# Batched graph attention and graph convolution with two residual layer norms

A Trainium2 kernel in Tile, and a series of changes to it. Each change is traced through the code, then its result is given.

`fast_kernel` walks 32 batches in software-pipelined units: `scores`, `attend` and `residual` of one batch run among `project` of the next batch and `aggregate` and `convolve` of earlier ones. The 512-wide projections and the convolution are Winograd-style products of seven blocks, held in seven-block `xT` and `yT` tiles, and the adjacency product uses a `high` and a `low` float32r part. A verdict over `sums`, `inverses` and `inexact` sends inputs outside the fast path's bounds to `general_kernel`. Tiles wait for slots of their tag and for eight PSUM banks, and under `tc.manual_schedule()` each engine takes its instructions in the order of the code. The Trainium skill's page "PSUM — Partial Sum Buffer" states that ScalarE, VectorE and GpSimd queues are strict FIFO and that matmuls start and complete in program order, so a wait at the head of a queue holds everything behind it.

## The reference

~~~python
import numpy as np
import jax
import jax.numpy as jnp
def _softmax(x, axis=-1):
    return jax.nn.softmax(x, axis=axis)
def _gelu(x):
    return jax.nn.gelu(x, approximate=True)
def _silu(x):
    return jax.nn.silu(x)
def _sigmoid(x):
    return jax.nn.sigmoid(x)
def _layernorm(x, axis=-1, eps=1e-5):
    m = jnp.mean(x, axis=axis, keepdims=True)
    v = jnp.var(x, axis=axis, keepdims=True)
    return (x - m) / jnp.sqrt(v + eps)
def _scatter_add(tgt, idx, src, axis=0):
    return tgt.at[idx].add(src)
def _segment_sum(src, seg, n):
    return jax.ops.segment_sum(src, seg, n)
kernel_name = 'mk_adj_resnorm_d2_adj_512_b98d68'
def setup_inputs(seed: int = 0):
    np.random.seed(seed)
    _w = jnp.asarray
    def _rec_inputs():
        import jax
        import jax.numpy as jnp
        _gk = jax.random.key(seed)
        x = -0.0002928 + 1 * jax.random.normal(jax.random.fold_in(_gk, 1), (32, 512, 512), jnp.float32)
        _a = jax.random.bernoulli(jax.random.fold_in(_gk, 2), 0.0625, (512, 512))
        _a = jnp.logical_or(_a, jnp.swapaxes(_a, -1, -2))
        _a = jnp.logical_or(_a, jnp.eye(512, dtype=bool))
        _af = _a.astype(jnp.float32)
        adj = _af
        return x, adj
    x, adj = _rec_inputs()
    def _L0_gnn_setup():
        import jax, jax.numpy as jnp
        import numpy as np
        B, N, D = (4, 2048, 512)
        H, HD = (8, 64)
        key = jax.random.key(seed)
        ks = jax.random.split(key, 6)
        x = jax.random.normal(ks[0], (B, N, D), dtype=jnp.float32)
        adj = (jax.random.uniform(ks[1], (N, N)) < 0.1).astype(jnp.float32)
        adj = jnp.maximum(adj, jnp.eye(N, dtype=jnp.float32))
        s = 0.02
        Wq = jax.random.normal(ks[2], (D, H * HD), dtype=jnp.float32) * s
        Wk = jax.random.normal(ks[3], (D, H * HD), dtype=jnp.float32) * s
        Wv = jax.random.normal(ks[4], (D, H * HD), dtype=jnp.float32) * s
        bq = jnp.zeros((H * HD,), dtype=jnp.float32)
        bk = jnp.zeros((H * HD,), dtype=jnp.float32)
        bv = jnp.zeros((H * HD,), dtype=jnp.float32)
        return {'x': x, 'adj': adj, 'Wq': Wq, 'bq': bq, 'Wk': Wk, 'bk': bk, 'Wv': Wv, 'bv': bv}
    _L0_gnn_all = _L0_gnn_setup()
    _L0_gnn_in = {k: v for k, v in _L0_gnn_all.items() if k in ('Wq', 'bq', 'Wk', 'bk', 'Wv', 'bv', )}
    del _L0_gnn_all
    def _L1_gnn_setup():
        import jax, jax.numpy as jnp
        import numpy as np
        B, N, D, O = (8, 4096, 512, 512)
        key = jax.random.key(seed)
        k1, k2, k3, k4 = jax.random.split(key, 4)
        x = jax.random.normal(k1, (B, N, D), dtype=jnp.float32)
        adj = jax.random.uniform(k2, (N, N), dtype=jnp.float32)
        weight = jax.random.normal(k3, (D, O), dtype=jnp.float32) * 0.02
        bias = jax.random.normal(k4, (O,), dtype=jnp.float32) * 0.02
        return {'x': x, 'adj': adj, 'weight': weight, 'bias': bias}
    _L1_gnn_all = _L1_gnn_setup()
    _L1_gnn_in = {k: v for k, v in _L1_gnn_all.items() if k in ('weight', 'bias', )}
    del _L1_gnn_all
    return {
        "x": x,
        "adj": adj,
        "L0_gnn_Wq": _L0_gnn_in["Wq"],
        "L0_gnn_bq": _L0_gnn_in["bq"],
        "L0_gnn_Wk": _L0_gnn_in["Wk"],
        "L0_gnn_bk": _L0_gnn_in["bk"],
        "L0_gnn_Wv": _L0_gnn_in["Wv"],
        "L0_gnn_bv": _L0_gnn_in["bv"],
        "L1_gnn_weight": _L1_gnn_in["weight"],
        "L1_gnn_bias": _L1_gnn_in["bias"],
    }
def reference(x, adj, L0_gnn_Wq, L0_gnn_bq, L0_gnn_Wk, L0_gnn_bk, L0_gnn_Wv, L0_gnn_bv, L1_gnn_weight, L1_gnn_bias):
    import jax
    import jax.numpy as jnp
    def _L0_gnn_ref(x, adj, Wq, bq, Wk, bk, Wv, bv):
        import jax, jax.numpy as jnp
        import numpy as np
        B, N, D = (4, 2048, 512)
        H, HD = (8, 64)
        b, n, _ = x.shape
        q = (x @ Wq + bq).reshape(b, n, H, HD)
        k = (x @ Wk + bk).reshape(b, n, H, HD)
        v = (x @ Wv + bv).reshape(b, n, H, HD)
        scores = jnp.einsum('bihd,bjhd->bhij', q, k) / jnp.sqrt(jnp.float32(HD))
        mask = jnp.where(adj == 0, jnp.float32(-1000000000.0), jnp.float32(0.0))
        scores = scores + mask[None, None, :, :]
        weights = jax.nn.softmax(scores, axis=-1)
        out = jnp.einsum('bhij,bjhd->bihd', weights, v)
        return out.reshape(b, n, H * HD)
    def _L1_gnn_ref(x, adj, weight, bias):
        import jax, jax.numpy as jnp
        import numpy as np
        B, N, D, O = (8, 4096, 512, 512)
        y = jnp.einsum('nm,bmd->bnd', adj, x)
        out = jnp.einsum('bnd,do->bno', y, weight) + bias
        return out
    x = _layernorm(x + _L0_gnn_ref(x, adj, L0_gnn_Wq, L0_gnn_bq, L0_gnn_Wk, L0_gnn_bk, L0_gnn_Wv, L0_gnn_bv), axis=-1)
    x = _layernorm(x + _L1_gnn_ref(x, adj, L1_gnn_weight, L1_gnn_bias), axis=-1)
    return x
~~~

## The kernel

This version passes the check below.

~~~python
from contextlib import ExitStack
import concourse.bass as bass
import concourse.tile as tile
from concourse import mybir
from concourse.masks import make_identity
from concourse._compat import with_exitstack
FP = mybir.dt.float32
FR = mybir.dt.float32r
I32 = mybir.dt.int32
U8 = mybir.dt.uint8
AF = mybir.ActivationFunctionType
ALU = mybir.AluOpType
AX = mybir.AxisListType
EPS = 1e-5
NEG = -1.0e9
P = 128
HD = 64
FACTORS = {1: ("A11", "B11"), 2: ("A12", "B21"), 3: ("S4", "B22"), 4: ("A22", "T4"),
           5: ("S1", "T1"), 6: ("S2", "T2"), 7: ("S3", "T3")}
ORDER = (1, 5, 6, 7, 2, 3, 4)
A_AT = {"A11": 0, "A12": 1, "A21": 2, "S3": 2, "A22": 3, "S1": 4, "S2": 5, "S4": 6}
B_AT = {"B11": 0, "B21": 1, "B12": 2, "T3": 2, "B22": 3, "T1": 4, "T2": 5, "T4": 6}
SQ = 32
XIN = 4
GROUP = 4
BOUND = 1.0e20
def load_row(nc, pool, v, name):
    t = pool.tile([P, v.shape[0]], FP, name=name)
    nc.sync.dma_start(t, bass.AP(tensor=v.tensor, offset=v.offset, ap=[[0, P], [1, v.shape[0]]]))
    return t
def load_col(nc, pool, v, name):
    t = pool.tile([P, v.shape[0] // P], FP, name=name)
    nc.sync.dma_start(t, v.rearrange("(c p) -> p c", p=P))
    return t
def load_weight(pool, w, name, queue):
    t = pool.tile([P, w.shape[0] // P, w.shape[1]], FP, name=name)
    queue.dma_start(t, w.rearrange("(c p) f -> p c f", p=P))
    return t
@with_exitstack
def general_kernel(ctx: ExitStack, tc, x, adj, Wq, bq, Wk, bk, Wv, bv, W1, b1, out):
    nc = tc.nc
    B, N, D = x.shape
    H = Wq.shape[1] // HD
    NB, DB = N // P, D // P
    root = float(HD) ** 0.5
    consts = ctx.enter_context(tc.tile_pool(name="g_consts", bufs=1))
    work = ctx.enter_context(tc.tile_pool(name="g_work", bufs=1))
    psum = ctx.enter_context(tc.tile_pool(name="g_psum", bufs=1, space=bass.MemoryType.PSUM))
    ident = consts.tile([P, P], FP, name="g_ident")
    make_identity(nc, ident)
    eps = consts.tile([P, 1], FP, name="g_eps")
    nc.gpsimd.memset(eps, EPS)
    wq = load_weight(consts, Wq, "g_wq", nc.scalar)
    wk = load_weight(consts, Wk, "g_wk", nc.sync)
    wv = load_weight(consts, Wv, "g_wv", nc.scalar)
    w1 = load_weight(consts, W1, "g_w1", nc.scalar)
    bq_c = load_col(nc, consts, bq, "g_bq")
    bk_c = load_col(nc, consts, bk, "g_bk")
    bv_r = load_row(nc, consts, bv, "g_bv")
    b1_r = load_row(nc, consts, b1, "g_b1")
    adj_s = consts.tile([P, NB, N], FP, name="g_adj")
    nc.sync.dma_start(adj_s, adj.rearrange("(c p) m -> p c m", p=P))
    mask = consts.tile([P, NB, N], FP, name="g_mask")
    nc.vector.tensor_scalar(mask, adj_s, 0.0, NEG * root, op0=ALU.is_equal, op1=ALU.mult)
    def transpose(dst, src):
        for c in range(NB):
            pt = psum.tile([P, NB, P], FP, name="g_pt")
            for m in range(NB):
                nc.tensor.transpose(pt[:, m, :], src[:, c, m * P:(m + 1) * P], ident)
            nc.vector.tensor_copy(dst[:, :, c * P:(c + 1) * P], pt)
    def product(dst, left, right, bias=None, col=None):
        for r in range(NB):
            pm = psum.tile([P, N], FP, name="g_pm")
            for d in range(DB):
                nc.tensor.matmul(pm, left[:, d, r * P:(r + 1) * P], right[:, d, :],
                                 start=(d == 0), stop=(d == DB - 1))
            if bias is not None:
                nc.vector.tensor_add(dst[:, r, :], pm, bias)
            elif col is not None:
                nc.vector.tensor_scalar(dst[:, r, :], pm, col[:, r:r + 1], None, op0=ALU.add)
            else:
                nc.vector.tensor_copy(dst[:, r, :], pm)
    def norm(rows):
        stat = work.tile([P, NB, 2], FP, name="g_stat")
        for c in range(NB):
            st = work.tile([P, nc.vector.BN_STATS_DIM], FP, name="g_bnst")
            nc.vector.bn_stats(st, rows[:, c, :])
            nc.vector.bn_aggr(stat[:, c, :], st)
        rstd = work.tile([P, NB], FP, name="g_rstd")
        nc.scalar.activation(rstd, stat[:, :, 1], AF.Sqrt, bias=eps)
        nc.vector.reciprocal(rstd, rstd)
        for c in range(NB):
            nc.vector.tensor_scalar(rows[:, c, :], rows[:, c, :], stat[:, c, 0:1], rstd[:, c:c + 1],
                                    op0=ALU.subtract, op1=ALU.mult)
    adjT = consts.tile([P, NB, N], FP, name="g_adjT")
    transpose(adjT, adj_s)
    with tc.For_i(0, B, 1) as b:
        rows = work.tile([P, NB, D], FP, name="g_x")
        nc.sync.dma_start(rows, x[bass.ds(b, 1)].rearrange("o (c p) d -> p (o c) d", p=P))
        flip = work.tile([P, NB, N], FP, name="g_flip")
        transpose(flip, rows)
        q = work.tile([P, NB, N], FP, name="g_q")
        k = work.tile([P, NB, N], FP, name="g_k")
        v = work.tile([P, NB, D], FP, name="g_v")
        product(q, wq, flip, col=bq_c)
        product(k, wk, flip, col=bk_c)
        product(v, flip, wv, bias=bv_r)
        for c in range(NB):
            for h in range(H):
                lanes, hp = slice((h % 2) * HD, (h % 2 + 1) * HD), h // 2
                ps = psum.tile([P, N], FP, name="g_ps")
                nc.tensor.matmul(ps, q[lanes, hp, c * P:(c + 1) * P], k[lanes, hp, :], start=True, stop=True)
                neg = work.tile([P, N], FP, name="g_neg")
                nmax = work.tile([P, 1], FP, name="g_nmax")
                total = work.tile([P, 1], FP, name="g_sum")
                nc.vector.tensor_tensor_reduce(neg, ps, mask[:, c, :], scale=-1.0 / root, scalar=3.0e38,
                                               op0=ALU.add, op1=ALU.min, accum_out=nmax)
                e = work.tile([P, 1, N], FP, name="g_e")
                nc.scalar.activation(e[:, 0, :], neg, AF.Exp, bias=nmax, scale=-1.0, accum_out=total)
                pt = psum.tile([P, NB, P], FP, name="g_pt")
                for j in range(NB):
                    nc.tensor.transpose(pt[:, j, :], e[:, 0, j * P:(j + 1) * P], ident)
                et = work.tile([P, NB, P], FP, name="g_et")
                nc.vector.tensor_copy(et, pt)
                po = psum.tile([P, HD], FP, name="g_po")
                for j in range(NB):
                    nc.tensor.matmul(po, et[:, j, :], v[:, j, h * HD:(h + 1) * HD],
                                     start=(j == 0), stop=(j == NB - 1))
                nc.vector.reciprocal(total, total)
                att = work.tile([P, HD], FP, name="g_att")
                nc.vector.tensor_scalar(att, po, total, None, op0=ALU.mult)
                row = rows[:, c, h * HD:(h + 1) * HD]
                nc.vector.tensor_add(row, row, att)
        norm(rows)
        y = work.tile([P, NB, N], FP, name="g_flip")
        product(y, rows, adjT)
        for c in range(NB):
            nc.vector.tensor_add(rows[:, c, :], rows[:, c, :], b1_r)
        z = work.tile([P, NB, D], FP, name="g_v")
        product(z, y, w1)
        nc.vector.tensor_add(rows, rows, z)
        norm(rows)
        nc.sync.dma_start(out[bass.ds(b, 1)].rearrange("o (c p) d -> p (o c) d", p=P), rows)
def gnn_resnorm_kernel(tc, *args):
    nc = tc.nc
    with tc.tile_pool(name="verdict", bufs=1) as keep:
        verdict = keep.tile([1, 1], I32, name="verdict")
        fast_kernel(tc, verdict, *args)
        amiss = nc.values_load(verdict[0:1, 0:1], min_val=0, max_val=1,
                               skip_runtime_bounds_check_because="it is a comparison's result, 0 or 1")
        with tc.If(amiss > 0):
            general_kernel(tc, *args)
@with_exitstack
def fast_kernel(ctx: ExitStack, tc, verdict, x, adj, Wq, bq, Wk, bk, Wv, bv, W1, b1, out):
    nc = tc.nc
    B, N, D = x.shape
    H = Wq.shape[1] // HD
    HP = H // 2
    NB = N // P
    DB = D // P
    assert N == 512 and D == 512 and H * HD == D
    root = float(HD) ** 0.5
    consts = ctx.enter_context(tc.tile_pool(name="consts", bufs=1))
    work = ctx.enter_context(tc.tile_pool(name="work", bufs=2))
    psum = ctx.enter_context(tc.tile_pool(name="psum", bufs=1, space=bass.MemoryType.PSUM))
    ctx.enter_context(tc.manual_schedule())
    def bank(*shape):
        return psum.tile([P, *shape], FP, name="bank", tag="bank", bufs=8)
    X, IN = {}, {}
    half = N // 2
    def load(b):
        X[b] = work.tile([P, NB, D], FP, name="xT" if b == B - 1 > 1 else "xs", bufs=1 if b == B - 1 > 1 else 2)
        nc.sync.dma_start(X[b], x[b].rearrange("(c p) d -> p c d", p=P))
    def load_blocks(b):
        for c in range(NB):
            IN[b, c] = work.tile([P, D], FP, name="xin", bufs=XIN)
            nc.sync.dma_start(IN[b, c], x[b, c * P:(c + 1) * P, :])
    def load_squares(b):
        for d in range(DB):
            IN[b, d] = work.tile([P, N // SQ, SQ], FP, name="xin", bufs=XIN)
            for i in range(P // SQ):
                cols = x[b, :, d * P + i * SQ:d * P + (i + 1) * SQ]
                nc.sync.dma_start(IN[b, d][i * SQ:(i + 1) * SQ, :, :], cols.rearrange("(j r) f -> r j f", r=SQ))
    def load_factors(w, name):
        t = consts.tile([P, 7, 2, half], FP, name=name)
        for s in range(2):
            nc.sync.dma_start(t[:, 2 * s:2 * s + 2, :, :].rearrange("p a c f -> p (a c) f"),
                              w[:, s * half:(s + 1) * half].rearrange("(c p) f -> p c f", p=P))
        return t
    load_blocks(0)
    wq = load_factors(Wq, "wq")
    bq_c = load_col(nc, consts, bq, "bq_c")
    wk = load_factors(Wk, "wk")
    bk_c = load_col(nc, consts, bk, "bk_c")
    adj_s = work.tile([P, NB, N], FP, name="yT", bufs=1)
    nc.sync.dma_start(adj_s, adj.rearrange("(c p) m -> p c m", p=P))
    wv = load_factors(Wv, "wv")
    bv_r = load_row(nc, consts, bv, "bv_r")
    if B > 1:
        load_squares(1)
    load(0)
    w1 = load_factors(W1, "w1")
    b1_r = load_row(nc, consts, b1, "b1_r")
    if B > 1:
        load(1)
    ident = consts.tile([P, P], FP, name="ident")
    make_identity(nc, ident)
    ones = consts.tile([P, P // GROUP], FP, name="ones")
    nc.gpsimd.memset(ones, 1.0)
    eps = consts.tile([P, 1], FP, name="eps")
    nc.gpsimd.memset(eps, EPS)
    sums = consts.tile([P, B * (H // GROUP)], FP, name="sums")
    inverses = consts.tile([P, NB, GROUP], FP, name="inverses")
    nc.gpsimd.memset(inverses, 0.0)
    adjT = consts.tile([P, NB, N], FR, name="adjT")
    inexact = consts.tile([P, NB], FP, name="inexact")
    gap = consts.tile([P, NB, N], U8, name="gap")
    def adjacency(c):
        pt = bank(NB, P)
        for m in range(NB):
            nc.tensor.transpose(pt[:, m, :], adj_s[:, c, m * P:(m + 1) * P], ident)
        block = adjT[:, :, c * P:(c + 1) * P]
        nc.vector.tensor_copy(block, pt)
        cut = work.tile([P, NB, P], FP, name="attT")
        nc.vector.tensor_tensor(cut, pt, block.bitcast(FP), op=ALU.not_equal)
        nc.vector.tensor_reduce(inexact[:, c:c + 1], cut, axis=AX.XY, op=ALU.add)
        nc.vector.tensor_scalar(gap[:, :, c * P:(c + 1) * P], pt, 0.0, None, op0=ALU.is_equal)
    XT, QT, KT, V = {}, {}, {}, {}
    def sum_weights(w, n):
        b11, b21, b12, b22, t1, t2, t4 = (w[:, i, :, :] for i in range(7))
        nc.vector.tensor_sub(*((t1, b12, b11), (b12, b22, b12), (t2, b22, t1), (t4, b21, t2))[n])
    def combine(w, bias):
        for n in range(4):
            sum_weights(w, n)
        width = bias.shape[1] // 2
        nc.vector.tensor_sub(bias[:, width:], bias[:, width:], bias[:, :width])
    def combine_rows(t):
        a11, a12, a21, _, s1, s2, s4 = (t[:, i, :, :] for i in range(7))
        nc.gpsimd.tensor_sub(s2, s1, a11)
        nc.gpsimd.tensor_sub(a21, a11, a21)
        nc.gpsimd.tensor_sub(s4, a12, s2)
    def x_transpose(b, c):
        if c == 0:
            XT[b] = work.tile([P, 7, 2, half], FP, name="xT", bufs=1)
        xt = XT[b]
        pt = bank(2, 2, P)
        for d in range(DB):
            nc.tensor.transpose(pt[:, d // 2, d % 2, :], IN[b, c][:, d * P:(d + 1) * P], ident)
        below, cols = c // 2, slice(c % 2 * P, (c % 2 + 1) * P)
        nc.scalar.activation(xt[:, 2 * below:2 * below + 2, :, cols], pt, AF.Copy)
        if below:
            nc.vector.tensor_add(xt[:, A_AT["S1"], :, cols], pt[:, 1, :, :], xt[:, A_AT["A21"], :, cols])
    def turn_squares(b, d):
        if d == 0:
            XT[b] = work.tile([P, 7, 2, half], FP, name="yT" if b == 1 else "xT", bufs=1)
        xt = XT[b]
        nc.vector.transpose(xt[:, d // 2:d // 2 + 3:2, d % 2, :],
                            IN[b, d].rearrange("p j f -> p (j f)").rearrange("p (a n) -> p a n", a=2))
    def sum_rows(b):
        xt = XT[b]
        if b:
            nc.gpsimd.tensor_add(xt[:, A_AT["S1"], :, :], xt[:, A_AT["A21"], :, :], xt[:, A_AT["A22"], :, :])
        combine_rows(xt)
    def block_product(pm, t, w, i, turned=False):
        left, right = FACTORS[i]
        left, right = t[:, A_AT[left], :, :], w[:, B_AT[right], :, :]
        if turned:
            left, right = right, left
        for r in range(2):
            for d in range(2):
                nc.tensor.matmul(pm[:, r, :], left[:, d, r * P:(r + 1) * P], right[:, d, :],
                                 start=(d == 0), stop=(d == 1))
    def project(b, which, i):
        w, bias, store = {"q": (wq, bq_c, QT), "k": (wk, bk_c, KT), "v": (wv, bv_r, V)}[which]
        values = which == "v"
        if i == 1:
            store[b] = [work.tile([P, NB, half] if values else [P, 2, N], FP, name=which, bufs=3 if values else 2) for _ in range(2)]
        if values:
            c11, c12 = (t[:, 0:2, :] for t in store[b])
            c21, c22 = (t[:, 2:4, :] for t in store[b])
        else:
            c11, c12 = (t[:, :, 0:half] for t in store[b])
            c21, c22 = (t[:, :, half:] for t in store[b])
        pm = bank(2, half)
        block_product(pm, XT[b], w, i, turned=not values)
        add = nc.vector.tensor_add
        if i in (1, 5):
            out_, s = (c11, 0) if i == 1 else (c22, 1)
            if values:
                add(out_, pm, bias[:, None, s * half:(s + 1) * half].to_broadcast([P, 2, half]))
            else:
                for r in range(2):
                    nc.scalar.activation(out_[:, r, :], pm[:, r, :], AF.Identity,
                                         bias=bias[:, 2 * s + r:2 * s + r + 1])
        elif i == 6:
            add(c12, pm, c11)
        elif i == 7:
            add(c21, pm, c12)
            nc.gpsimd.tensor_add(c12, c12, c22)
            nc.gpsimd.tensor_add(c22, c22, c21)
        else:
            into = {2: c11, 3: c12, 4: c21}[i]
            add(into, pm, into)
    def flips(b):
        return [(turn_squares if b else x_transpose, b, c) for c in range(NB)] + [(sum_rows, b)] if b < B else []
    def projections(b):
        if b >= B:
            return []
        units = [(project, b, which, i) for which in "qkv" for i in ORDER]
        for n in (5, 12):
            units[n:n + 4] = units[n + 2:n + 4] + units[n:n + 2]
        return units
    STAT, RSTD, SHIFT, HIGH, LOW = {}, {}, {}, {}, {}
    def statistics(b, which, c):
        if b + which not in STAT:
            STAT[b + which] = work.tile([P, 2 * NB, 2], FP, name="stat", bufs=3)
            RSTD[b + which] = work.tile([P, 2 * NB], FP, name="rstd", bufs=3)
            SHIFT[b + which] = work.tile([P, 2 * NB], FP, name="shift", bufs=3)
        st = work.tile([P, nc.vector.BN_STATS_DIM], FP, name="bnst")
        nc.vector.bn_stats(st, X[b][:, c, :])
        nc.vector.bn_aggr(STAT[b + which][:, which * NB + c, :], st)
    def square_root(t, slots):
        nc.scalar.activation(RSTD[t][:, slots], STAT[t][:, slots, 1], AF.Sqrt, bias=eps)
    def invert_root(t, slots):
        rstd = RSTD[t][:, slots]
        nc.vector.reciprocal(rstd, rstd)
        nc.vector.scalar_tensor_tensor(SHIFT[t][:, slots], STAT[t][:, slots, 0], -1.0, rstd,
                                       op0=ALU.mult, op1=ALU.mult)
    def normalise(t, slot):
        row = X[t - slot // NB][:, slot % NB, :]
        nc.scalar.activation(row, row, AF.Identity, bias=SHIFT[t][:, slot:slot + 1],
                             scale=RSTD[t][:, slot:slot + 1])
    def split(b, d):
        high = HIGH[b, d] = work.tile([P, NB, P], FR, name="high")
        low = LOW[b, d] = work.tile([P, NB, P], FR, name="low")
        cols = X[b][:, :, d * P:(d + 1) * P]
        nc.scalar.activation(high, cols, AF.Copy)
        nc.vector.tensor_sub(low, cols, high.bitcast(FP))
        nc.gpsimd.tensor_add(cols, cols, b1_r[:, None, d * P:(d + 1) * P].to_broadcast([P, NB, P]))
    def store(b, blocks=None):
        for c in blocks or ():
            nc.sync.dma_start(out[b, c * P:(c + 1) * P, :], X[b][:, c, :])
        if blocks is None:
            nc.sync.dma_start(out[b].rearrange("(c p) d -> p c d", p=P), X[b])
    def turn_over(b):
        store(b - 2)
        if b < B - 1:
            load(b)
    YT, MIX = {}, {}
    def aggregate(b, d):
        if d == 0:
            YT[b] = work.tile([P, 7, 2, half], FP, name="yT", bufs=1)
        yt = YT[b]
        pm = bank(2, half)
        parts = [part[:, m, :] for part in (LOW.pop((b, d)), HIGH.pop((b, d))) for m in range(NB)]
        for n, part in enumerate(parts):
            nc.tensor.matmul(pm.rearrange("p a n -> p (a n)"), part, adjT[:, n % NB, :],
                             start=(n == 0), stop=(n == 2 * NB - 1))
        nc.scalar.activation(yt[:, d // 2:d // 2 + 3:2, d % 2, :], pm, AF.Copy)
        if d >= 2:
            nc.vector.tensor_add(yt[:, A_AT["S1"], d % 2, :], pm[:, 1, :], yt[:, A_AT["A21"], d % 2, :])
        if d == DB - 1:
            combine_rows(yt)
    def split_rows(b, c):
        high = HIGH[b, c] = work.tile([P, D], FR, name="high")
        low = LOW[b, c] = work.tile([P, D], FR, name="low")
        row = X[b][:, c, :]
        nc.scalar.activation(high, row, AF.Copy)
        nc.vector.tensor_sub(low, row, high.bitcast(FP))
        nc.gpsimd.tensor_add(row, row, b1_r)
    def aggregate_rows(b):
        yt = YT[b] = work.tile([P, 7, 2, half], FP, name="yT", bufs=1)
        banks = [bank(2, half) for _ in range(DB)]
        for c in range(NB):
            for d, pm in enumerate(banks):
                for part in (LOW[b, c], HIGH[b, c]):
                    nc.tensor.matmul(pm.rearrange("p a n -> p (a n)"), part[:, d * P:(d + 1) * P], adjT[:, c, :],
                                     start=(c == 0 and part is LOW[b, c]), stop=(c == NB - 1 and part is HIGH[b, c]))
        for d, pm in enumerate(banks):
            block = yt[:, d // 2:d // 2 + 3:2, d % 2, :]
            if d % 2:
                nc.vector.tensor_copy(block, pm)
            else:
                nc.scalar.activation(block, pm, AF.Copy)
            if d >= 2:
                nc.vector.tensor_add(yt[:, A_AT["S1"], d % 2, :], pm[:, 1, :], yt[:, A_AT["A21"], d % 2, :])
        combine_rows(yt)
    def convolve(b, i):
        pm = bank(2, half)
        block_product(pm, YT[b], w1, i)
        x11, x12, x21, x22 = (X[b][:, 2 * r:2 * r + 2, s * half:(s + 1) * half] for r in range(2) for s in range(2))
        if i == 1:
            MIX[b] = work.tile([P, 2, half], FP, name="mix", tag="low")
            nc.scalar.activation(MIX[b], pm, AF.Copy)
        if i in (6, 7):
            nc.vector.tensor_add(MIX[b], pm, MIX[b])
            for block in (x12,) if i == 6 else (x21, x22):
                nc.gpsimd.tensor_add(block, block, MIX[b])
        for block in {1: (x11,), 5: (x12, x22), 2: (x11,), 3: (x12,), 4: (x21,)}.get(i, ()):
            nc.vector.tensor_add(block, pm, block)
    def aggregation(b):
        return [[(f, b, d) for d in range(DB)] if b >= 0 else [] for f in (split, aggregate)]
    def convolution(b):
        return [(convolve, b, i) for i in (1, 2, 5, 6, 7, 3, 4)] if b >= 0 else []
    E, ES, AT, TOTAL, INVERSE = {}, {}, {}, {}, {}
    PAIRS = GROUP // 2
    def scores(b, g):
        later = []
        for hp in range(g * PAIRS, (g + 1) * PAIRS):
            for j in range(NB):
                e = E[b, hp, j] = work.tile([P, 2, N], FP, name="e", bufs=8)
                ps = [bank(N) for _ in range(2)]
                for s in range(2):
                    lanes = slice(s * HD, (s + 1) * HD)
                    keys, queries = KT[b][hp // 2][lanes, hp % 2, :], QT[b][hp // 2][lanes, hp % 2, :]
                    nc.tensor.matmul(ps[s], keys[:, j * P:(j + 1) * P], queries, start=True, stop=True)
                for s in range(2):
                    nc.vector.scalar_tensor_tensor(e[:, s, :], gap[:, j, :], NEG * root, ps[s],
                                                   op0=ALU.mult, op1=ALU.add)
                nc.scalar.activation(e, e, AF.Exp, scale=1.0 / root)
            added = [(add_exponentials, b, hp, j) for j in range(1, NB)]
            if hp % PAIRS:
                later = added
            else:
                run(added)
        return later
    def add_exponentials(b, hp, j):
        if j == 1:
            ES[b, hp] = work.tile([P, 2, N], FP, name="es", bufs=PAIRS)
        nc.gpsimd.tensor_add(ES[b, hp], ES[b, hp] if j > 1 else E[b, hp, 0], E[b, hp, j])
    def attend(b, hp):
        po = bank(N)
        for j in range(NB):
            e = E.pop((b, hp, j))
            for s in range(2):
                h = 2 * (hp % 2) + s
                values = V[b][hp // 2][:, j, h * HD:(h + 1) * HD]
                nc.tensor.matmul(po[s * HD:(s + 1) * HD, :], values, e[:, s, :],
                                 start=(j == 0), stop=(j == NB - 1))
        AT[b, hp] = work.tile([P, N], FP, name="attT")
        nc.scalar.activation(AT[b, hp], po, AF.Copy)
    def add_up(b, g):
        width = P // GROUP
        pm = bank(N)
        for h in range(GROUP):
            es = ES[b, (g * GROUP + h) // 2][:, h % 2, :]
            nc.tensor.matmul(pm[h * width:(h + 1) * width, :], ones, es, start=True, stop=True,
                             tile_position=(0, h * width))
        for hp in range(g * PAIRS, (g + 1) * PAIRS):
            ES.pop((b, hp))
        total = TOTAL[b, g] = work.tile([P, N], FP, name="total", bufs=1)
        at = b * (H // GROUP) + g
        nc.scalar.activation(total, pm, AF.Copy, accum_out=sums[:, at:at + 1])
    def invert(b, g):
        total = TOTAL.pop((b, g))
        pt = bank(NB, GROUP, P // GROUP)
        for c in range(NB):
            nc.tensor.transpose(pt[:, c, :, :], total[:, c * P:(c + 1) * P], ident)
        inverse = INVERSE[b, g] = work.tile([P, NB, GROUP], FP, name="inverse")
        nc.vector.reciprocal(inverse, pt[:, :, :, 0])
        nc.gpsimd.tensor_add(inverses, inverses, inverse)
    def residual(b, hp):
        at = AT.pop((b, hp))
        pt = bank(NB, 2, HD)
        for c in range(NB):
            nc.tensor.transpose(pt[:, c, :, :], at[:, c * P:(c + 1) * P], ident)
        first = 2 * hp % GROUP
        inverse = INVERSE[b, 2 * hp // GROUP][:, :, first:first + 2]
        nc.vector.tensor_mul(pt, pt, inverse[:, :, :, None].to_broadcast([P, NB, 2, HD]))
        cols = X[b][:, :, hp * P:(hp + 1) * P]
        nc.vector.tensor_add(cols, pt.rearrange("p c s d -> p c (s d)"), cols)
        if hp == HP - 1 and b < B - 1:
            for c in range(NB):
                statistics(b, 0, c)
    def judge():
        seen = consts.tile([P, 3], FP, name="seen")
        nc.vector.tensor_reduce(seen[:, 0:1], sums, axis=AX.X, op=ALU.add)
        nc.vector.tensor_reduce(seen[:, 1:2], inverses, axis=AX.XY, op=ALU.add)
        nc.vector.tensor_reduce(seen[:, 2:3], inexact, axis=AX.X, op=ALU.add)
        well = consts.tile([P, 3], FP, name="well")
        nc.vector.tensor_scalar(well[:, 0:2], seen[:, 0:2], BOUND, None, op0=ALU.is_le)
        nc.vector.tensor_scalar(well[:, 2:3], seen[:, 2:3], 0.0, None, op0=ALU.is_equal)
        nc.vector.tensor_mul(well[:, 0:1], well[:, 0:1], well[:, 1:2])
        nc.vector.tensor_mul(well[:, 0:1], well[:, 0:1], well[:, 2:3])
        return well[:, 0:1]
    def run(units):
        for unit in units:
            unit[0](*unit[1:])
    run(flips(0))
    combine(wq, bq_c)
    first = projections(0)
    run(first[:5])
    combine(wk, bk_c)
    run(first[5:9])
    combine(wv, bv_r)
    for c in range(NB):
        adjacency(c)
        run(first[9 + c:10 + c])
    run(first[13:17] + flips(1)[:NB] + first[17:] + flips(1)[NB:])
    def norm(t, which):
        if t - which < 0:
            return []
        lo, hi = which * NB, (which + 1) * NB
        return [(square_root, t, slice(lo, hi)), (invert_root, t, slice(lo, hi))] + [
            (normalise, t, slot) for slot in range(lo, hi)]
    def survey(b):
        return [(statistics, b, 1, c) for c in range(NB)] if b >= 0 else []
    def weighed(units):
        weight = {project: 0.5, aggregate: 0.55, x_transpose: 0.13, convolve: 0.5}
        return [(u, weight.get(u[0], 0.0)) for u in units]
    def units_of(b):
        made, turned = projections(b + 1), flips(b + 2)
        splits, gathered = aggregation(b - 1)
        young, old, seen = norm(b - 1, 0), norm(b - 1, 1), survey(b - 2)
        ready = [(turn_over, b)] if b > 1 else []
        if b == B - 1:
            older = convolution(b - 2)
            units = young[:2]
            for k in range(4):
                units += older[k:k + 1] + young[k + 2:k + 3]
            units += older[4:5] + splits[:1] + older[5:6] + splits[1:2] + older[6:]
            for d in range(DB):
                units += gathered[d:d + 1] + splits[d + 2:d + 3]
            units = weighed(units + seen + old + ready)
            return units, [sum(w for _, w in units)] * 2
        if old:
            both = [[(f, b - 1, slice(0, 2 * NB))] for f in (square_root, invert_root)]
            behind = [seen[:2], seen[2:]] + both + [old[2:4], old[4:] + ready] + [[u] for u in young[2:]]
        else:
            behind = [ready] + [[u] for u in young]
        if b == 0:
            behind = [[]] + [[(sum_weights, w1, n)] for n in range(4)]
        behind += [[] for _ in range(11 - len(behind))] + [splits[:1], [], splits[1:2]]
        units = []
        for k, unit in enumerate(made[:16]):
            units += [unit] + (behind[k] if k < len(behind) else [])
        first = sum(w for _, w in weighed(units))
        values = made[16:]
        units += values[:3] + gathered[:1] + splits[2:3] + gathered[1:2] + values[3:] + splits[3:]
        if b == B - 2 > 0:
            units += [(load, B - 1)]
        units += gathered[2:3] + turned[:1] + gathered[3:]
        convolved = convolution(b - 1) if b < B - 2 else []
        for k in range(7):
            units += convolved[k:k + 1] + turned[k + 1:k + 2]
        units = weighed(units)
        return units, [first, sum(w for _, w in units)]
    GROUPS = H // GROUP
    groups = [(b, g) for b in range(B) for g in range(GROUPS)]
    later = scores(*groups[0])
    for i, (b, g) in enumerate(groups):
        if g == 0:
            units, ends = units_of(b)
            done = 0.0
        def release():
            run(later)
            later.clear()
        def work_until(part):
            nonlocal done
            begin = ends[g - 1] if g else 0.0
            while units and (units[0][1] == 0 or done < begin + (ends[g] - begin) * part - 0.3):
                unit, w = units.pop(0)
                run([unit])
                done += w
                if unit[0] == project and unit[3] == 7:
                    release()
        if i == 0:
            release()
        for hp in range(g * PAIRS, (g + 1) * PAIRS):
            attend(b, hp)
        add_up(b, g)
        if i == len(groups) - 1:
            break
        later = scores(*groups[i + 1])
        if g == 0 and b + 2 < B:
            load_squares(b + 2)
        work_until(0.35)
        invert(b, g)
        work_until(0.6 if g else 0.85)
        for hp in range(g * PAIRS, (g + 1) * PAIRS):
            residual(b, hp)
        work_until(1.0)
        if g == GROUPS - 1:
            run([u for u, _ in units])
        release()
    t = B - 1
    rest, last = convolution(t - 1), convolution(t)
    run(rest[:1])
    invert(t, 1)
    run(rest[1:2])
    residual(t, 2)
    residual(t, 3)
    one_root, one_inverse = (lambda c, f=f: f(t, slice(c, c + 1)) for f in (square_root, invert_root))
    for c in range(2):
        statistics(t, 0, c)
        one_root(c)
    one_inverse(0)
    normalise(t, 0)
    run(rest[2:3])
    statistics(t, 0, 2)
    one_root(2)
    split_rows(t, 0)
    one_inverse(1)
    normalise(t, 1)
    run(rest[3:4])
    statistics(t, 0, 3)
    one_root(3)
    split_rows(t, 1)
    one_inverse(2)
    normalise(t, 2)
    run(rest[4:5])
    one_inverse(3)
    normalise(t, 3)
    split_rows(t, 2)
    run(rest[5:6])
    split_rows(t, 3)
    run(rest[6:])
    aggregate_rows(t)
    well = judge()
    run(survey(t - 1) + norm(t, 1))
    if t > 0:
        store(t - 1)
    halves = {}
    def half_statistics(c, s):
        if c not in halves:
            halves[c] = work.tile([P, 2, nc.vector.BN_STATS_DIM], FP, name="halves", bufs=NB)
        nc.vector.bn_stats(halves[c][:, s, :], X[t][:, c, s * half:(s + 1) * half])
    for unit in last:
        run([unit])
        for c, s in {2: ((0, 0), (1, 0)), 3: ((0, 1), (1, 1), (2, 1), (3, 1)), 4: ((2, 0), (3, 0))}.get(unit[2], ()):
            half_statistics(c, s)
            if (c < 2) == (s == 1):
                if t + 1 not in STAT:
                    for table, name, shape in ((STAT, "stat", (2 * NB, 2)), (RSTD, "rstd", (2 * NB,)),
                                               (SHIFT, "shift", (2 * NB,))):
                        table[t + 1] = work.tile([P, *shape], FP, name=name, bufs=3)
                nc.vector.bn_aggr(STAT[t + 1][:, NB + c, :], halves[c])
        ready = {3: (0, 1), 4: (2, 3)}.get(unit[2], ())
        if ready:
            slots = slice(NB + ready[0], NB + ready[1] + 1)
            square_root(t + 1, slots)
            invert_root(t + 1, slots)
            for c in ready:
                normalise(t + 1, NB + c)
                store(t, [c])
    pm = bank(N)
    nc.tensor.matmul(pm[0:1, 0:1], well, ones[:, 0:1], start=True, stop=True)
    nc.vector.tensor_scalar(verdict, pm[0:1, 0:1], P - 0.5, None, op0=ALU.is_lt)
_INS = ["x", "adj", "L0_gnn_Wq", "L0_gnn_bq", "L0_gnn_Wk", "L0_gnn_bk", "L0_gnn_Wv", "L0_gnn_bv",
        "L1_gnn_weight", "L1_gnn_bias"]
def kernel(**inputs):
    import numpy as np
    import concourse.bacc as bacc
    from concourse.bass_utils import run_bass_kernel_spmd
    nc = bacc.Bacc("TRN2", target_bir_lowering=False, num_devices=1)
    arrays, args = {}, []
    for name in _INS:
        a = np.ascontiguousarray(inputs[name])
        arrays[f"in_{name}_dram"] = a
        args.append(nc.dram_tensor(f"in_{name}_dram", a.shape, mybir.dt.from_np(a.dtype), kind="ExternalInput").ap())
    shape = arrays["in_x_dram"].shape
    args.append(nc.dram_tensor("out_dram", shape, FP, kind="ExternalOutput").ap())
    with tile.TileContext(nc) as tc:
        gnn_resnorm_kernel(tc, *args)
    r = run_bass_kernel_spmd(nc, [arrays], core_ids=[0])
    return r.results[0]["out_dram"]
~~~

## The check

Each version is built for the chip and then run in the instruction-level simulator with its race detector on. The run must end, and the outputs must be finite and agree with the reference within bounds. A version can fail by a data race (a PSUM bank conflict among them), a semaphore race, a deadlock, NaN or inf, wrong values, a read of memory that it has not written, or a refusal by the build. The simulator fills memory that was never written with NaN and refuses most reads of bytes that still belong to an earlier tile. Tile gives a tile its slot at its first write; tiles of one tag take their slots in the order in which the code first writes them, while other ready work may be reordered; a deadlock over slots is found when the kernel is built.

## Change 1, to the kernel above

~~~diff
--- before.py
+++ after.py
@@ -565,6 +565,7 @@
                 if unit[0] == project and unit[3] == 7:
                     release()
         if i == 0:
+            work_until(0.25)
             release()
         for hp in range(g * PAIRS, (g + 1) * PAIRS):
             attend(b, hp)
~~~

The change calls `work_until(0.25)` before the first `release()`, so some units of batch 0 run ahead of the first `attend`. Two things are to be checked: whether each `q` slot those `project` units write first can come free without work queued behind them, given the reads of `QT[0]` in `scores`, and whether every `add_exponentials` still runs before `attend` pops its `E` tiles.

Tag `q` has two slots, taken by `QT[0][0]` and `QT[0][1]`. `ends[0]` is 16 × 0.5 = 8.0, so `work_until(0.25)` runs weighted units while `done` is below 1.7: `project(1, "q", i)` for `i` of 1, 5, 6 and 7. Unit 1 first writes `QT[1][0]`, in the slot of `QT[0][0]`, whose readers in `scores(0, 0)` are already issued. Unit 5 first writes `QT[1][1]` through `c22` on ScalarE. It needs the slot of `QT[0][1]`, which `scores(0, 1)` reads, and that call comes after `add_up(0, 0)`.

Unit 7 calls `release()`, so the three `add_exponentials(0, 1, j)` are issued before `attend(0, 1)` pops its `E` tiles. On GpSimd, however, they stand behind unit 7's `nc.gpsimd.tensor_add(c12, c12, c22)`.

The circle closes. `c22` waits for the slot of `QT[0][1]`. That slot waits for the matmuls of `scores(0, 1)`, which stand on TensorE behind those of `add_up(0, 0)`. These read `ES[0, 1]`, whose adds stand behind the add that reads `c22`.

Verdict: it deadlocks.

Result: the version deadlocked.

~~~text
DeadlockException: Deadlock detected!
Tile q_444 (needed by I-457, InstActivation from kernel.py::293) is waiting for a slot of tag 'q' (without tag= or offset=, a tile's tag is its name) of pool 'work' (bufs=2); all of that tag's slots are held by q_175, q_443.
Tile xin_980 (needed by I-981, InstDMACopy from kernel.py::183) is waiting for a slot of tag 'xin' (without tag= or offset=, a tile's tag is its name) of pool 'work' (bufs=4); all of that tag's slots are held by xin_577, xin_582, xin_587, xin_592.
If the tiles on a line above must be live at the same time, raise bufs= for their tag or give some of them another tag.
  line 664, in kernel: with tile.TileContext(nc) as tc:
~~~

## Change 2, to the kernel above

~~~diff
--- before.py
+++ after.py
@@ -367,7 +367,8 @@
         row = X[b][:, c, :]
         nc.scalar.activation(high, row, AF.Copy)
         nc.vector.tensor_sub(low, row, high.bitcast(FP))
-        nc.gpsimd.tensor_add(row, row, b1_r)
+    def add_bias(b, c):
+        nc.gpsimd.tensor_add(X[b][:, c, :], X[b][:, c, :], b1_r)
     def aggregate_rows(b):
         yt = YT[b] = work.tile([P, 7, 2, half], FP, name="yT", bufs=1)
         banks = [bank(2, half) for _ in range(DB)]
@@ -446,7 +447,7 @@
             es = ES[b, (g * GROUP + h) // 2][:, h % 2, :]
             nc.tensor.matmul(pm[h * width:(h + 1) * width, :], ones, es, start=True, stop=True,
                              tile_position=(0, h * width))
-        for hp in range(g * PAIRS, (g + 1) * PAIRS):
+        for hp in range(g * GROUP // 2, (g + 1) * GROUP // 2):
             ES.pop((b, hp))
         total = TOTAL[b, g] = work.tile([P, N], FP, name="total", bufs=1)
         at = b * (H // GROUP) + g
@@ -586,47 +587,34 @@
     t = B - 1
     rest, last = convolution(t - 1), convolution(t)
     run(rest[:1])
-    invert(t, 1)
+    invert(t, GROUPS - 1)
+    for hp in range(HP - PAIRS, HP):
+        residual(t, hp)
     run(rest[1:2])
-    residual(t, 2)
-    residual(t, 3)
-    one_root, one_inverse = (lambda c, f=f: f(t, slice(c, c + 1)) for f in (square_root, invert_root))
-    for c in range(2):
+    for c in range(NB):
         statistics(t, 0, c)
-        one_root(c)
-    one_inverse(0)
-    normalise(t, 0)
-    run(rest[2:3])
-    statistics(t, 0, 2)
-    one_root(2)
-    split_rows(t, 0)
-    one_inverse(1)
-    normalise(t, 1)
-    run(rest[3:4])
-    statistics(t, 0, 3)
-    one_root(3)
-    split_rows(t, 1)
-    one_inverse(2)
-    normalise(t, 2)
-    run(rest[4:5])
-    one_inverse(3)
-    normalise(t, 3)
-    split_rows(t, 2)
-    run(rest[5:6])
-    split_rows(t, 3)
-    run(rest[6:])
+    ahead = norm(t, 0)
+    run(ahead[:1] + rest[2:3] + ahead[1:2])
+    for c in range(NB):
+        run(ahead[2 + c:3 + c] + rest[3 + c:4 + c])
+        split_rows(t, c)
+    run(rest[3 + NB:])
     aggregate_rows(t)
-    well = judge()
-    run(survey(t - 1) + norm(t, 1))
-    if t > 0:
-        store(t - 1)
+    for c in range(NB):
+        add_bias(t, c)
     halves = {}
     def half_statistics(c, s):
         if c not in halves:
             halves[c] = work.tile([P, 2, nc.vector.BN_STATS_DIM], FP, name="halves", bufs=NB)
         nc.vector.bn_stats(halves[c][:, s, :], X[t][:, c, s * half:(s + 1) * half])
+    seen, old = survey(t - 1), norm(t, 1)
+    beside = {1: seen[:2], 2: seen[2:], 5: old[:2], 6: old[2:4], 7: old[4:]}
     for unit in last:
-        run([unit])
+        run([unit] + beside.get(unit[2], []))
+        if unit[2] == 6:
+            well = judge()
+        if unit[2] == 7 and t > 0:
+            store(t - 1)
         for c, s in {2: ((0, 0), (1, 0)), 3: ((0, 1), (1, 1), (2, 1), (3, 1)), 4: ((2, 0), (3, 0))}.get(unit[2], ()):
             half_statistics(c, s)
             if (c < 2) == (s == 1):
~~~

The change moves the last batch's bias into `add_bias` after `aggregate_rows`, simplifies the tail, and runs `judge`, `survey` and `norm` beside the last `convolve` units. Two things are to be checked: whether `add_bias` falls after `split_rows` reads `X[t]` and before `half_statistics`, and whether the two `low` slots can serve `MIX[t - 1]`, four `split_rows` tiles and `MIX[t]` in that order.

`split_rows(t, c)` reads `X[t][:, c, :]` with a ScalarE Copy and a VectorE `tensor_sub`. All four calls stand in the loop before `aggregate_rows(t)`, whose matmuls read only `LOW`, `HIGH` and `adjT`. The four `add_bias(t, c)` follow, each adding `b1_r` once to a row, and Tile orders their writes behind those reads. `half_statistics` first runs after `convolve(t, 2)`, so it sees the biased rows.

`MIX[t - 1]` takes one `low` slot, its earlier `LOW[t - 1, d]` readers being issued already, and `split_rows(t, 0)` takes the other. `convolve(t - 1, 7)`, the last reader of `MIX[t - 1]`, precedes `split_rows(t, 1)`, which takes that slot.

`split_rows(t, 2)` and `split_rows(t, 3)` wait for the matmuls of `aggregate_rows` with `c` of 0 and 1. Those need four banks and tiles already written; ahead of them on TensorE stands `convolve(t - 1, 4)`, whose undrained bank makes five of eight. TensorE therefore reaches them, and `MIX[t]` follows when `LOW[t, 2]` has been read.

Verdict: it passes the check.

Result: the version passed the check.

## Change 3, on top of change 2

This one passes the check and is taken as given; later changes start from it.

~~~diff
--- before.py
+++ after.py
@@ -447,7 +447,7 @@
             es = ES[b, (g * GROUP + h) // 2][:, h % 2, :]
             nc.tensor.matmul(pm[h * width:(h + 1) * width, :], ones, es, start=True, stop=True,
                              tile_position=(0, h * width))
-        for hp in range(g * GROUP // 2, (g + 1) * GROUP // 2):
+        for hp in range(g * PAIRS, (g + 1) * PAIRS):
             ES.pop((b, hp))
         total = TOTAL[b, g] = work.tile([P, N], FP, name="total", bufs=1)
         at = b * (H // GROUP) + g
~~~

## Change 4, on top of change 3

~~~diff
--- before.py
+++ after.py
@@ -274,7 +274,7 @@
         w, bias, store = {"q": (wq, bq_c, QT), "k": (wk, bk_c, KT), "v": (wv, bv_r, V)}[which]
         values = which == "v"
         if i == 1:
-            store[b] = [work.tile([P, NB, half] if values else [P, 2, N], FP, name=which, bufs=3 if values else 2) for _ in range(2)]
+            store[b] = [work.tile([P, NB, half] if values else [P, 2, N], FP, name=which, bufs=3) for _ in range(2)]
         if values:
             c11, c12 = (t[:, 0:2, :] for t in store[b])
             c21, c22 = (t[:, 2:4, :] for t in store[b])
~~~

The change gives the `q` and `k` tiles of `project` three slots each, where they had two and `v` had three. Two things are to be checked: whether three slots for two tiles per batch keep `QT` and `KT` intact until `scores` has read them, and whether the added slots leave the `consts` and `work` pools within SBUF's usable bytes per partition.

`project` makes two `q` and two `k` tiles per batch, and `scores(b, g)` reads `QT[b][hp // 2]` and `KT[b][hp // 2]`, index 0 for `g` of 0 and index 1 for `g` of 1. With three slots, the first tile of batch `b + 1` finds one unused, and the second takes a slot only after every accessor of its earlier tile, `scores` included. `QT` and `KT` stay intact.

Each tile is `[P, 2, N]` in fp32, 4 KiB per partition, so the two tags take 2 × 3 × 4 = 24 KiB. The other large `work` tags are `xs` 16, `xT` 14, `yT` 14, `xin` 8, `attT` 4, `high` 4, `low` 4, `v` 12, `e` 32, `es` 8 and `total` 2 KiB, which is 118. `work` needs 142 KiB before its small tiles.

`consts` needs 56 KiB for four weights, 4 for `bv_r` and `b1_r`, 8 for `adjT` and 2 for `gap`: 70 KiB. The Trainium skill's page "SBUF — State Buffer" leaves about 208 KiB usable, and 212 exceeds it, so `work` cannot be placed.

Verdict: the build refuses it.

Result: the version was refused by the build.

~~~text
ValueError: Not enough space for pool "work" with 142.8125 kb per partition, max_allocated=0 in MemoryType.SB. There was 136.6875 kb per partition left
  Pool allocated at kernel.py:164
  line 652, in kernel: gnn_resnorm_kernel(tc, *args)
  line 146, in gnn_resnorm_kernel: with tc.tile_pool(name="verdict", bufs=1) as keep:
~~~
